# A change to a kernel

A Trainium2 kernel in raw Bass. Each change is traced through the code before it is run; then its result is given, and at the end why.

## The inputs

From the reference program:

~~~python
kernel_name = 'mk_xattn_ffn_d2_seqx_r8_cf6c20'
~~~

The reference program's inputs, by name, type and shape:

~~~text
x: float32 [2, 512, 128]
ctx_1024: float32 [2, 77, 128]
L0_xattn_Wqkv: float32 [384, 128]
L0_xattn_Wout: float32 [128, 128]
L0_xattn_b_out: float32 [128]
L0_xattn_Wgate: float32 [128, 128]
L0_xattn_b_gate: float32 [128]
L0_xattn_gamma: float32 [128]
L0_xattn_beta: float32 [128]
L0_ffn_Wg: float32 [128, 8]
L0_ffn_bg: float32 [8]
L0_ffn_W1: float32 [8, 128, 512]
L0_ffn_b1: float32 [8, 512]
L0_ffn_W2: float32 [8, 512, 128]
L0_ffn_b2: float32 [8, 128]
L1_xattn_W_Q: float32 [128, 128]
L1_xattn_b_Q: float32 [128]
L1_xattn_W_K: float32 [128, 128]
L1_xattn_b_K: float32 [128]
L1_xattn_W_V: float32 [128, 128]
L1_xattn_b_V: float32 [128]
L1_xattn_W_O: float32 [128, 128]
L1_xattn_b_O: float32 [128]
L1_ffn_router_w: float32 [8, 128]
L1_ffn_w1: float32 [8, 128, 512]
L1_ffn_w2: float32 [8, 512, 128]
~~~

## The kernel

This version passes the check below. Parts that the changes do not touch are left out, as marked.

~~~python
import numpy as np
import concourse.bass as bass
from concourse import mybir
from contextlib import ExitStack
B, T, D = 2, 512, 128
KV = 77
H, DH = 16, 8
P = 128
TILES = B * T // P
TB = T // P
KP = KV + 1
Q4 = 4
# ... lines 13 to 15 left out
ST = 3 * H // Q4 * DH
GT = 2
GROUPS = TILES // GT
GQ = GT * P
UG = H // Q4
UNITS = UG * GROUPS
AHEAD = 2
RING = 4
E, K2 = 8, 2
FF = 512
FC = FF // P
# ... lines 27 to 43 left out
C_IOTA = C_MASK + Q4
C_PAIR = C_IOTA + E
C_BROW = C_PAIR + TILES * K2
C_BCOL = C_BROW + TB * KP
# ... lines 48 to 59 left out
             dict(attended=5, residual=7, hidden=8, choose=10, slots=11)]
ACT_STEPS = [dict(projected3=4, tanh3=5, projected=5, tanh=7, copies=8, turned=9),
             dict(copies=9, turned=7)]
POOL_STEPS = [dict(deviation=10, residual=12, send=15),
# ... lines 64 to 73 stand in the diff
               [(-1, "tokens", 0), (-1, "keys", 0), (-1, "high", 0), (-1, "tokens", 1), (-1, "high", 1),
# ... lines 75 to 81 stand in the diff
                (-1, "stack", 0), (-1, "low", 2), (-1, "stack", 1), (0, "low", 3), (1, "stack", 2),
                (2, "stack", 3)]]
WEIGHT_TURNS = [[6, 7, 8, 9], [3, 4, 5, 6]]
def at_turn(queries, turn):
    return [(name, g) for when, name, g in queries if when == turn]
def due(steps, u):
    for name, delay in steps.items():
        g, rest = divmod(u - delay - (UG - 1), UG)
# ... lines 90 to 94 left out
def bias_factors():
    pos = np.arange(BN, dtype=np.float64)
    dist = np.abs(pos[None, :] - pos[:, None])
    bias = np.exp(-dist * 0.1) - dist * 0.05
    def weights(out):
        inv = BN / out
        at = (np.arange(out) + 0.5) * inv - 0.5
        w = np.maximum(0.0, 1.0 - np.abs(at[None, :] - np.arange(BN)[:, None]) / max(inv, 1.0))
        return w / w.sum(axis=0, keepdims=True)
    over_keys = bias @ weights(KV)
# ... lines 105 to 108 left out
def constants():
# ... lines 110 to 117 left out
    for t, (by_key, by_token) in enumerate(bias_factors()):
        for first in (0, LOW):
            c[first:first + NEAR, C_BROW + t * KP:C_BROW + t * KP + KV] = by_key
            c[first:first + NEAR, C_BCOL + t * P:C_BCOL + (t + 1) * P] = by_token
    part = np.arange(P)[:, None]
    own = np.where(part < ST, part // DH % Q4, part - ST)
    c[:, C_MASK:C_MASK + Q4] = own == np.arange(Q4)[None, :]
# ... lines 125 to 128 left out
def two_block_kernel(nc, x, ctx, consts, sq, cols, rows, wg, wr, w1b, w2b, w1d, w2d, out):
# ... lines 130 to 134 left out
    with ExitStack() as stack:
        def sb(name, shape, dt=F32):
            return stack.enter_context(nc.sbuf_tensor(name, shape, dt))
        def sem(name):
            return stack.enter_context(nc.semaphore(name))
# ... lines 140 to 143 left out
        col = sb("col", [P, V_END])
        row = sb("row", [P, R_END])
        router = sb("router", [P, 2, E])
        w1hi = sb("w1hi", [P, E, FF], F32R)
# ... lines 148 to 154 stand in the diff
        hidk = sb("hidk", [P, TILES, K2, ROW])
        hidb = sb("hidb", [P, TILES, D])
        pairu = sb("pairu", [P, E, SC], U32)
        xres = sb("xres", [P, TILES, D])
        hid = sb("hid", [P, TILES, D])
        base = sb("base", [P, TILES, D])
        norm = sb("norm", [P, TILES, D])
        ctxs = sb("ctxs", [KV, B, D])
        ctxn = sb("ctxn", [KV, B, D])
# ... lines 164 to 168 left out
        kinT = sb("kinT", [P, B, KV])
# ... lines 170 to 173 left out
        sel = sb("sel", [P, 2, UG, ST], F32R)
        kT = sb("kT", [P, B, KP])
        ropek = sb("ropek", [P, B, KV])
        khi = sb("khi", [P, B, KP], F32R)
        klo = sb("klo", [P, B, KP], F32R)
        krep = sb("krep", [ST, UG, B * KP])
        qst = sb("qst", [P, UG, B * T], F32R)
# ... lines 181 to 187 stand in the diff
        spare = sb("spare", [1, 4])
        one = sb("one", [1, P])
        attT = sb("attT", [P, B, T])
        numden = cst[:, 0:2 * GQ].rearrange("p (i t) -> p i t", i=2)
# ... lines 192 to 194 left out
        gbias = sb("gbias", [P, E])
        logit = sb("logit", [P, TILES, E])
        top = sb("top", [P, TILES, 8])
        topi = sb("topi", [P, TILES, 8], U32)
        topf = sb("topf", [P, TILES, K2])
        pick = sb("pick", [P, TILES, K2, E])
        picked = sb("picked", [P, TILES, E], BF16)
        ranked = sb("ranked", [P, TILES, K2, E])
        rank = sb("rank", [P, TILES, K2])
        slot = sb("slot", [P, TILES, K2])
        over = sb("over", [P, TILES, K2])
        slotu = sb("slotu", [P, TILES, K2], U32)
        wdif = sb("wdif", [P, TILES])
        wexp = sb("wexp", [P, TILES])
# ... lines 209 to 214 left out
        ye = probT[:].rearrange("p g h q -> p (g h q)")[:, 0:E * SC * D].rearrange("p (e c d) -> p e c d", e=E, c=SC)
        got = xe[:].rearrange("p e c d -> p (e c d)")[:, 0:TILES * K2 * D]\
            .rearrange("p (t k d) -> p t k d", t=TILES, k=K2)
        raw = hT[:].rearrange("p a f s -> p (a f s)").rearrange("p (n e f) -> p n e f", e=PIECE, f=FF)
        most = sb("most", [P, 1])
        mostu = sb("mostu", [P, 1], U32)
# ... lines 221 to 232 stand in the diff
        s_x = [sem(f"x_loaded{b}") for b in range(B)]
        s_sq = sem("square_weights_loaded")
        s_cst = sem("constants_loaded")
# ... lines 236 to 244 left out
        s_set = sem("constants_set")
        s_iset = sem("ident_steps")
# ... lines 247 to 265 left out
        s_qstA = sem("q_stack_half_ACT")
        s_qstD = sem("q_stack_half_DVE")
# ... lines 268 to 274 left out
        s_pkTsb = [sem(f"maxima_in_stack{m}") for m in range(2)]
# ... lines 276 to 280 left out
        s_nd = [sem(f"attended_in_sbuf{m}") for m in range(2)]
# ... lines 282 to 297 left out
        s_pick = [sem(f"picked{m}") for m in range(2)]
# ... lines 299 to 320 left out
        def place(u):
            g, j = divmod(u, UG)
            return g // (GROUPS // B), GQ * g, j
        def stacked(g, i):
            return (qst[0:ST, 2 * i:2 * i + 2, GQ * g:GQ * g + GQ],
                    ps[0:ST, STACK_BANKS[g] + i, :].rearrange("p (j t) -> p j t", j=2))
# ... lines 327 to 331 left out
        block = stack.enter_context(nc.Block())
        @block.sync
        def _(sp):
# ... lines 335 to 338 left out
            square = sq.rearrange("p (n d) -> p n d", d=D)
            sp.dma_start(sqw[:, 0:W_FIRST, :], square[:, 0:W_FIRST, :]).then_inc(s_sq, 16)
            sp.dma_start(sqw[:, W_FIRST:, :], square[:, W_FIRST:, :]).then_inc(s_rows, 16)
# ... lines 342 to 344 left out
            def blanks(m):
                for e in range(E):
                    sp.dma_start(sent[m][e * SLOT:(e + 1) * SLOT, :].rearrange("(c p) d -> p c d", p=P),
                                 blank[:]).then_inc(s_blank[m], 16)
                for n in range(TILES):
                    sp.dma_start(back[m][n * GQ:(n + 1) * GQ, :].rearrange("(c p) d -> p c d", p=P),
                                 blank[:, 0:K2, 0:D]).then_inc(s_blank[m], 16)
# ... lines 352 to 356 left out
            sp.wait_ge(s_set, 2)
# ... lines 358 to 389 left out
                sp.wait_ge(s_sum[1], GT * (g + 1))
                sp.dma_start(ot[:, GT * g:GT * g + GT, :], xres[:, GT * g:GT * g + GT, :]).then_inc(s_out, 16)
            sp.wait_ge(s_out, 16 * GROUPS)
# ... lines 393 to 399 stand in the diff
            pool.memset(vpad[:], 0.0).then_inc(s_iset, 1)
            pool.memset(one[:], 1.0).then_inc(s_iset, 1)
            pool.memset(sel[:].bitcast(F32), 0.0).then_inc(s_iset, 1)
# ... lines 403 to 410 stand in the diff
                ins.then_inc(s_pool, 1)
                pool.wait_ge(s_pool, step[0])
            count = [0]
            def deviations(var, parts=P):
                count[0] += 1
                pool.wait_ge(s_var, count[0])
                link(pool.tensor_scalar_add(vare[0:parts, var], mv[0:parts, var, 1], EPS))
# ... lines 418 to 433 left out
            def residual(g):
                pool.wait_ge(s_hid[1], g + 1)
                pool.tensor_tensor(base[:, of_group(g), :], xres[:, of_group(g), :], hidk[:, of_group(g), 0, 0:D],
                                   ALU.add).then_inc(s_base, 1)
# ... lines 438 to 468 left out
            def rotary_sum(g):
                pool.wait_ge(s_rope, g + 1)
                q = q32[:, g % 2, :]
                pool.tensor_tensor(q, q, ropeb[:, g % 2, :], ALU.add).then_inc(s_qsum, 1)
# ... lines 473 to 478 left out
            deviations(slice(0, B), KV)
            for b in range(B):
                deviations(of_batch(b))
            pool.affine_select(out=tri[:], in_=tri[:], compare_op=ALU.is_gt, fill=0.0, base=0,
                               pattern=[[1, P]], channel_multiplier=-1).then_inc(s_set, 1)
# ... lines 484 to 490 stand in the diff
            pool.tensor_copy(sel[:, 0, :, 2 * n:3 * n], blocks).then_inc(s_set, 1)
            for b in range(B):
                deviations(of_batch(b))
            for g in range(GROUPS):
                rotary_sum(g)
                low_queries(g)
            pool.wait_ge(s_rows, 64)
            pool.wait_ge(s_cst, 32)
            for b in range(B):
                s = of_batch(b)
                pool.tensor_tensor(base[:, s, :], xres[:, s, :], hid[:, s, :], ALU.add).then_inc(s_hbase, 1)
# ... lines 502 to 506 left out
            step[0] += 1
            pool.wait_ge(s_pool, step[0])
# ... lines 509 to 515 left out
        def _(act):
# ... lines 517 to 520 left out
            for b in range(B):
                own = cst[ST:ST + Q4, C_MASK:C_MASK + Q4].unsqueeze(1).unsqueeze(3).broadcast_to([Q4, UG, Q4, KP])
                act.activation(kst[ST:ST + Q4, b].rearrange("p (j q) k -> p j q k", j=UG), own, ACT.Identity)\
                   .then_inc(s_kones, 1)
            def high_weights(m, k):
                act.wait_ge(s_w1[k], 16 * (m + 1))
                act.copy(w1hi[:, PIECE * k:PIECE * k + PIECE, :], raw[:, k % RAWS]).then_inc(s_w1hi[m], 1)
            def load_table(func, n):
                act.activation(spare[0:1, n:n + 1], one[0:1, 0:1], func)
# ... lines 530 to 536 stand in the diff
                g, rest = divmod(u - AHEAD - 1, UG)
                if rest == UG - 1 and 0 <= g < GROUPS:
# ... lines 539 to 545 stand in the diff
                        act.wait_ge(s_pv[a], u - RING + 1)
                    act.activation(probT[0:KV, u % RING].rearrange("p (i q) t -> p i (q t)", i=2),
                                   ps[0:KV, BK:BK + 2, :], ACT.Exp).then_inc(s_exp[a], 1)
                if u + 1 < UNITS:
                    maxima(a, u + 1)
            def tanh(a, g):
                act.wait_ge(s_z, g + 1)
                act.activation(norm[:, GT * g:GT * g + GT, :], ps[:, BY, 0:GQ].rearrange("p (t d) -> p t d", t=GT),
                               ACT.Tanh, scale=0.5).then_inc(s_tanh, 1)
            def projected(a, g):
                act.wait_ge(s_yz, g + 1)
                act.activation(yT, ps[:, BY, 0:GQ], ACT.Identity, bias=col[:, V_BOUT:V_BOUT + 1]).then_inc(s_yT, 1)
            def copies(m, g):
                act.wait_ge(s_hid[m], g + 1)
                s = slice(GT * g, GT * g + GT)
                act.copy(hidk[:, s, 1, 0:D], hidk[:, s, 0, 0:D]).then_inc(s_hidk[m], 1)
            def turned(m, g):
                act.wait_ge(s_hTp[m], g + 1)
                b, at = divmod(g, GROUPS // B)
                act.copy(inT[:, b, GQ * at:GQ * at + GQ], ps[:, BR, 0:GQ]).then_inc(s_hTsb[m], 1)
# ... lines 566 to 569 left out
            def experts(m):
                act.wait_ge(s_w1lo[m], PIECES)
                for e in range(E):
                    for f in range(FC):
                        n = FC * e + f
                        act.wait_ge(s_up[m], n + 1)
                        if e >= 2:
                            act.wait_ge(s_down[m], e - 1)
                        bias = col[:, V_B1 + n:V_B1 + n + 1] if m == 0 else 0.0
                        act.activation(hT[:, e % 2, f, 0:CAP[m]], ps[:, 2 + n % 4, 0:CAP[m]], ACT.Silu,
# ... lines 580 to 586 stand in the diff
                b, at = divmod(g, GROUPS // B)
                dst = inT[:, b, GQ * at:GQ * at + GQ]
                if a == 0:
                    act.activation(dst, ps[:, tokens_bank(g), 0:GQ], ACT.Identity, scale=col[:, V_GAMMA:V_GAMMA + 1],
                                   bias=col[:, V_BETA:V_BETA + 1]).then_inc(s_inT, 1)
                else:
                    act.copy(dst, ps[:, tokens_bank(g), 0:GQ]).then_inc(s_inT, 1)
            def high_queries(a, g):
                if g >= 2:
                    act.wait_ge(s_qrep, GROUPS * a + g - 1)
                if a == 0:
                    act.wait_ge(s_qsum, g + 1)
                    act.copy(qhi[:, g % 2, :], q32[:, g % 2, :]).then_inc(s_qhi, 1)
                else:
                    act.wait_ge(s_q, GROUPS + g + 1)
                    act.activation(qhi[:, g % 2, :], ps[:, queries_bank(g), 0:GQ], ACT.Identity,
                                   bias=col[:, V_BQ:V_BQ + 1]).then_inc(s_qhi, 1)
            def stack_half(a, g):
                act.wait_ge(s_qrep, GROUPS * a + g + 1)
                act.copy(*stacked(g, 0)).then_inc(s_qstA, 1)
            def query_steps(a, turn):
                for name, g in at_turn(ACT_QUERIES[a], turn):
# ... lines 609 to 612 left out
                    elif name == "stack":
# ... lines 614 to 616 left out
            for a in range(2):
# ... lines 618 to 631 left out
                if a == 0:
                    with overflows(act):
                        for e in range(E):
                            for b in range(B):
                                n = B * e + b
                                for f in range(FC):
# ... lines 638 to 640 left out
                                    act.activation(overh[:, f, :], ps[:, f, :], ACT.Silu,
                                                   bias=col[:, V_B1 + FC * e + f:V_B1 + FC * e + f + 1])\
                                       .then_inc(s_osilu, 1)
        @block.vector
        def _(dve):
            order = {s_dve: 0, s_oorder: 0}
            def link(ins, on=s_dve):
                order[on] += 1
                ins.then_inc(on, 1)
                dve.wait_ge(on, order[on])
            def variances(src, n, at, parts=P):
                for k in range(n):
                    last = dve.bn_stats(stats[0:parts, at + k, :], src[:, k, :])
                link(last)
                for k in range(n):
                    last = dve.bn_aggr(mv[0:parts, at + k, :], stats[0:parts, at + k, :])
                last.then_inc(s_var, 1)
            group = [0]
            def normed(dst, src, n, at, parts=P):
                group[0] += 1
                dve.wait_ge(s_rstd, group[0])
                for k in range(n):
                    last = dve.tensor_scalar(dst[:, k, :], src[:, k, :], mv[0:parts, at + k, 0:1],
                                             rstd[0:parts, at + k:at + k + 1], ALU.subtract, ALU.mult)
                return last
            def attention(a, u):
                if u < UNITS:
                    dve.wait_ge(s_sc[a], u + 1)
                    s = ps[:, BS:BS + 2, 0:Q4 * KP].rearrange("p i (q k) -> p i q k", q=Q4)[:, :, :, 0:KV]
                    dve.tensor_reduce(peak[:, u % 2], s, AX.X, ALU.max, negate=True).then_inc(s_peak[a], 1)
            def rows_of(g):
                return slice(GT * g, GT * g + GT)
            def attended(a, g):
                dve.wait_ge(s_nd[a], g + 1)
                b, at = divmod(g, GROUPS // B)
                link(dve.reciprocal(rden, numden[:, 1]))
                dve.tensor_tensor(attT[:, b, GQ * at:GQ * at + GQ], numden[:, 0], rden, ALU.mult)\
                   .then_inc(s_att[a], 1)
            def projected(a, g):
# ... lines 680 to 683 left out
                dve.tensor_tensor(ytok[:, rows_of(g), :], ps[:, BY, GQ:2 * GQ].rearrange("p (t d) -> p t d", t=GT),
                                  hidb[:, rows_of(g), :], ALU.subtract).then_inc(s_yread, 1)
            def residual(a, g):
                s = rows_of(g)
                if a == 0:
                    dve.wait_ge(s_tanh, g + 1)
                    dve.wait_ge(s_yread, g + 1)
                    link(dve.scalar_tensor_tensor(out=ytok[:, s, :], in0=norm[:, s, :], scalar=1.0, in1=ytok[:, s, :],
                                                  op0=ALU.add, op1=ALU.mult))
                    link(dve.scalar_tensor_tensor(out=xres[:, s, :], in0=ytok[:, s, :], scalar=0.5, in1=base[:, s, :],
                                                  op0=ALU.mult, op1=ALU.add))
                else:
                    dve.wait_ge(s_yz, GROUPS + g + 1)
                    bo = row[:, R_BO:R_BO + D].unsqueeze(1).broadcast_to([P, GT, D])
                    dve.tensor_tensor(ytok[:, s, :], ps[:, BY, 0:GQ].rearrange("p (t d) -> p t d", t=GT), bo, ALU.add)\
                       .then_inc(s_yread, 1)
                    dve.wait_ge(s_yread, GROUPS + g + 1)
                    link(dve.tensor_tensor(xres[:, s, :], xres[:, s, :], ytok[:, s, :], ALU.add))
# ... lines 702 to 706 left out
            def choose(m, g):
                s = rows_of(g)
                dve.wait_ge(s_log[m], g + 1)
                lp = ps[:, BR, 0:GT * E].rearrange("p (t e) -> p t e", t=GT)
                if m == 0:
                    bg = gbias[:].unsqueeze(1).broadcast_to([P, GT, E])
                    link(dve.scalar_tensor_tensor(out=logit[:, s, :], in0=lp, scalar=GATE_DIV, in1=bg,
                                                  op0=ALU.mult, op1=ALU.add))
                else:
                    link(dve.tensor_copy(logit[:, s, :], lp))
                for t in range(GT * g, GT * g + GT):
                    last = dve.max(top[:, t, :], logit[:, t, :])
                link(last)
# ... lines 720 to 722 left out
                last.then_inc(s_dve, 1)
                dve.tensor_tensor(wdif[:, s], top[:, s, 1], top[:, s, 0], ALU.subtract).then_inc(s_dif[m], 1)
                dve.wait_ge(s_dve, order[s_dve])
                link(dve.tensor_copy(topf[:, s, :], topi[:, s, 0:K2]))
                iota = cst[:, C_IOTA:C_IOTA + E].unsqueeze(1).unsqueeze(1).broadcast_to([P, GT, K2, E])
                link(dve.tensor_tensor(pick[:, s], topf[:, s, :].unsqueeze(3).broadcast_to([P, GT, K2, E]), iota,
                                       ALU.is_equal))
                dve.tensor_tensor(picked[:, s, :], pick[:, s, 0, :], pick[:, s, 1, :], ALU.add).then_inc(s_pick[m], 1)
            def slots(m, g):
                s = rows_of(g)
                dve.wait_ge(s_rank[m], g + 1)
                rp = ps[:, BR, P:P + GT * E].rearrange("p (t e) -> p t e", t=GT)
                link(dve.tensor_tensor(ranked[:, s], pick[:, s], rp.unsqueeze(2).broadcast_to([P, GT, K2, E]), ALU.mult))
                link(dve.tensor_reduce(rank[:, s, :], ranked[:, s], AX.X, ALU.add))
                dve.tensor_scalar(over[:, s, :], rank[:, s, :], float(CAP[m]), float(NSLOT), ALU.is_ge, ALU.mult)
                link(dve.scalar_tensor_tensor(out=slot[:, s, :], in0=topf[:, s, :], scalar=float(SLOT),
                                              in1=rank[:, s, :], op0=ALU.mult, op1=ALU.add))
                dve.tensor_tensor(slotu[:, s, :], slot[:, s, :], over[:, s, :], ALU.add).then_inc(s_slot[m], 1)
                if m == 0 and g == GROUPS - 1:
                    link(dve.tensor_reduce(most[:], ps[:, BR, 2 * P:2 * P + E], AX.X, ALU.max))
                    dve.tensor_copy(mostu[:], most[:]).then_inc(s_most, 1)
            def keys_and_values(a):
                dve.wait_ge(s_kv, a + 1)
                kp = ps[:, 2, 0:B * KV].rearrange("p (b k) -> p b k", b=B)
                k = kT[:, :, 0:KV]
                if a == 0:
                    kr = ps[:, 2, 256:256 + B * KV].rearrange("p (b k) -> p b k", b=B)
                    cos = cst[:, C_COS:C_COS + KV].unsqueeze(1).broadcast_to([P, B, KV])
                    sin = cst[:, C_SIN:C_SIN + KV].unsqueeze(1).broadcast_to([P, B, KV])
                    link(dve.memset(kT[:, :, KV:KP], 0.0))
                    link(dve.scalar_tensor_tensor(out=k, in0=kp, scalar=SCALE, in1=cos, op0=ALU.mult, op1=ALU.mult))
                    link(dve.scalar_tensor_tensor(out=ropek[:], in0=kr, scalar=SCALE, in1=sin, op0=ALU.mult, op1=ALU.mult))
                    link(dve.tensor_tensor(k, k, ropek[:], ALU.add))
                else:
                    link(dve.tensor_scalar(k, kp, col[:, V_BK:V_BK + 1], SCALE, ALU.add, ALU.mult))
                link(dve.tensor_copy(khi[:], kT[:]))
                dve.tensor_tensor(klo[:], kT[:], khi[:].bitcast(F32), ALU.subtract).then_inc(s_ksplit, 1)
                if a == 0:
                    dve.wait_ge(s_iset, 6)
                for b in range(B):
                    v = ps[0:KV, 3, b * D:(b + 1) * D].rearrange("p (g j d) -> p g j d", g=4, j=4)
                    for j in range(4):
                        dst = vpad[:, b, j:H:4, DH * j:DH * j + DH]
                        if a == 0:
                            last = dve.tensor_copy(dst, v[:, :, j, :])
                        else:
                            bv = row[0:KV, R_BV:R_BV + D].rearrange("p (g j d) -> p g j d", g=4, j=4)
                            last = dve.tensor_tensor(dst, v[:, :, j, :], bv[:, :, j, :], ALU.add)
                last.then_inc(s_kvfree, 1)
            def stack_keys(a, b):
                dve.wait_ge(s_krepsb, a + 1)
                own = cst[0:ST, C_MASK:C_MASK + Q4].unsqueeze(1).unsqueeze(3).broadcast_to([ST, UG, Q4, KP])
                dve.tensor_tensor(kst[0:ST, b].rearrange("p (j q) k -> p j q k", j=UG),
                                  krep[:, :, b * KP:(b + 1) * KP].unsqueeze(2).broadcast_to([ST, UG, Q4, KP]), own,
                                  ALU.mult).then_inc(s_kvsb, 1)
            def next_context(m, g):
                if g == GROUPS - 1:
                    dve.wait_ge(s_ctxT, 2)
                    dve.tensor_copy(kinT[:], ps[:, BS, 0:B * KV].rearrange("p (b k) -> p b k", b=B)).then_inc(s_kin, 1)
# ... lines 782 to 791 left out
            def queries(g):
                at = GQ * (g % (GROUPS // B))
# ... lines 794 to 796 left out
                dve.tensor_tensor(q32[:, g % 2, :], ps[:, queries_bank(g), 0:GQ], cst[:, C_COS + at:C_COS + at + GQ], ALU.mult)
                dve.tensor_tensor(ropeb[:, g % 2, :], ps[:, queries_bank(g), GQ:2 * GQ], cst[:, C_SIN + at:C_SIN + at + GQ],
                                  ALU.mult).then_inc(s_rope, 1)
            def low_queries(g):
# ... lines 801 to 803 left out
                dve.scalar_tensor_tensor(out=qlo[:, g % 2, :], in0=ps[:, queries_bank(g), 0:GQ], scalar=col[:, V_BQ:V_BQ + 1],
                                         in1=qhi[:, g % 2, :].bitcast(F32), op0=ALU.add, op1=ALU.subtract)\
                   .then_inc(s_qlo, 1)
            def stack_half(a, g):
                dve.wait_ge(s_qrep, GROUPS * a + g + 1)
                dve.tensor_copy(*stacked(g, 1)).then_inc(s_qstD, 1)
            def experts(m):
# ... lines 811 to 819 left out
                def outputs(e):
# ... lines 821 to 823 left out
                    for c in range(SC):
                        n = chunk_rows(CAP[m], c)
                        src = ps[0:n, 6 + e % 2, c * P:(c + 1) * P]
                        if m == 0:
                            last = dve.tensor_tensor(ye[0:n, e, c, :], src, row[0:n, R_B2 + e * D:R_B2 + (e + 1) * D],
                                                     ALU.add)
                        else:
                            last = dve.tensor_copy(ye[0:n, e, c, :], src)
                    last.then_inc(s_ye[m], 1)
                def weights():
                    dve.wait_ge(s_wexp[m], 1)
                    link(dve.tensor_scalar(wden[:], wexp[:], 1.0, None, ALU.add))
                    link(dve.reciprocal(wtok[:, :, 0], wden[:]))
                    link(dve.tensor_tensor(wtok[:, :, 1], wexp[:], wtok[:, :, 0], ALU.mult))
# ... lines 838 to 844 left out
            def combine(m, g):
                src = xres if m == 0 else base
# ... lines 847 to 850 left out
                for t in tiles:
                    last = dve.scalar_tensor_tensor(out=norm[:, t, :], in0=got[:, t, 0, :], scalar=wtok[:, t, 0:1],
                                                    in1=src[:, t, :], op0=ALU.mult, op1=ALU.add)
                link(last)
                for t in tiles:
                    dve.scalar_tensor_tensor(out=xres[:, t, :], in0=got[:, t, 1, :], scalar=wtok[:, t, 1:2],
                                             in1=norm[:, t, :], op0=ALU.mult, op1=ALU.add).then_inc(s_sum[m], 1)
# ... lines 858 to 863 left out
            def bias_parts():
                dve.wait_ge(s_cstb, 16)
                by_key = cst[:, C_BROW:C_BROW + TB * KP].rearrange("p (t k) -> p t k", t=TB)
# ... lines 867 to 871 left out
            variances(ctxs[:], B, 0, KV)
            normed(ctxn[:], ctxs[:], B, 0, KV).then_inc(s_ctxn, 1)
# ... lines 874 to 884 left out
            dve.tensor_scalar(kinT[:], ps[:, 0, 0:B * KV].rearrange("p (b k) -> p b k", b=B),
                              col[:, V_GAMMA:V_GAMMA + 1], col[:, V_BETA:V_BETA + 1], ALU.mult, ALU.add)\
# ... lines 887 to 892 left out
            def query_steps(a, turn):
                for name, g in at_turn(DVE_QUERIES[a], turn):
# ... lines 895 to 898 left out
                    elif name == "rotated":
                        queries(g)
                    elif name == "low":
                        low_queries(g)
                    elif name == "stack":
# ... lines 904 to 910 left out
            link(dve.tensor_scalar(gbias[:], row[:, R_BG:R_BG + E], GATE_DIV, None, ALU.mult))
# ... lines 912 to 917 left out
            with overflows(dve):
                link(dve.tensor_tensor(ranked[:], pick[:], over[:].unsqueeze(3).broadcast_to([P, TILES, K2, E]),
                                       ALU.mult), s_oorder)
                link(dve.tensor_tensor(ranked[:], ranked[:], wtok[:].unsqueeze(3).broadcast_to([P, TILES, K2, E]),
                                       ALU.mult), s_oorder)
                link(dve.tensor_tensor(wover[:], ranked[:, :, 0, :], ranked[:, :, 1, :], ALU.add), s_oorder)
                link(dve.tensor_scalar(wover[:], wover[:], 1.0 / NSLOT, None, ALU.mult), s_oorder)
                for e in range(E):
                    b2 = row[:, R_B2 + e * D:R_B2 + (e + 1) * D].unsqueeze(1).broadcast_to([P, TB, D])
                    for b in range(B):
                        dve.wait_ge(s_odown, B * e + b + 1)
                        y = ytok[:, 0:TB, :]
                        dve.tensor_tensor(y, ps[:, 4, :].rearrange("p (t d) -> p t d", t=TB), b2, ALU.add)\
                           .then_inc(s_osum, 1)
                        dve.wait_ge(s_osum, B * e + b + 1)
                        for k in range(TB):
                            t = TB * b + k
                            last = dve.scalar_tensor_tensor(out=xres[:, t, :], in0=y[:, k, :], scalar=wover[:, t, e:e + 1],
                                                            in1=xres[:, t, :], op0=ALU.mult, op1=ALU.add)
                        link(last, s_oorder)
# ... lines 938 to 944 left out
            for g in range(GROUPS):
                combine(1, g)
        @block.tensor
# ... lines 948 to 954 stand in the diff
                                     start=True, stop=True, is_transpose=True)
                return last
            def scores(a, u):
                b, at, j = place(u)
                if j == 0:
                    pe.wait_ge(s_qstA, GROUPS * a + u // UG + 1)
                    pe.wait_ge(s_qstD, GROUPS * a + u // UG + 1)
# ... lines 962 to 965 left out
                for i in range(GT):
                    last = pe.matmul(ps[:, BS + i, 0:Q4 * KP], qst[0:ST, j, at + i * P:at + (i + 1) * P],
                                     kst[0:ST, b, Q4 * j:Q4 * j + Q4, :].rearrange("p q k -> p (q k)"),
                                     start=True, stop=True)
                last.then_inc(s_sc[a], 1)
# ... lines 971 to 978 stand in the diff
                pe.wait_ge(s_pkTsb[a], u + 1)
                if u == 0:
                    pe.wait_ge(s_qstA, GROUPS * a + 2)
                    pe.wait_ge(s_qstD, GROUPS * a + 2)
# ... lines 983 to 986 left out
                for q in range(Q4):
                    last = pe.matmul(ps[0:KP, BK + q // 2, GQ * (q % 2):GQ * (q % 2) + GQ],
                                     kst[0:ST + Q4, b, Q4 * j + q, :], qst[0:ST + Q4, j, at:at + GQ],
                                     start=True, stop=(a == 1))
                    for i in range(GT if a == 0 else 0):
                        t = (at // P + i) % TB
                        o = GQ * (q % 2) + i * P
                        last = pe.matmul(ps[0:KP, BK + q // 2, o:o + P], bkey[0:LOW + NEAR, t, :],
                                         btok[0:LOW + NEAR, t, :], start=False, stop=(i == GT - 1))
                last.then_inc(s_st[a], 1)
            def attend(a, u):
                b, at, j = place(u)
                pe.wait_ge(s_exp[a], u + 1)
                if u == 0:
                    pe.wait_ge(s_qstA, GROUPS * (a + 1))
                    pe.wait_ge(s_qstD, GROUPS * (a + 1))
# ... lines 1003 to 1013 stand in the diff
                if g >= 1:
                    pe.wait_ge(s_tanh if a == 0 else s_yread, g if a == 0 else GROUPS + g)
                b, at = divmod(g, GROUPS // B)
                q0 = GQ * at
                if a == 0:
                    pe.matmul(ps[:, BY, 0:GQ], weight("out0"), attT[:, b, q0:q0 + GQ], start=True, stop=True)
                for k in range(GT):
                    o = (GQ if a == 0 else 0) + k * D
                    last = pe.matmul(ps[:, BY, o:o + D], attT[:, b, q0 + k * P:q0 + (k + 1) * P],
                                     weight("out0" if a == 0 else "o1"), start=True, stop=True)
                last.then_inc(s_yz, 1)
            def gate(a, g):
                pe.wait_ge(s_yT, g + 1)
                pe.wait_ge(s_yread, g + 1)
                for k in range(GT):
                    z = ps[:, BY, k * D:(k + 1) * D]
# ... lines 1030 to 1032 left out
            def turn(m, g):
# ... lines 1034 to 1038 left out
                transposed(BR, lambda k: hidk[:, GT * g + k, 0, 0:D], GT).then_inc(s_hTp[m], 1)
            def logits(m, g):
                pe.wait_ge(s_hTsb[m], g + 1)
                b, at = divmod(g, GROUPS // B)
                for k in range(GT):
                    q0 = GQ * at + k * P
                    last = pe.matmul(ps[:, BR, k * E:(k + 1) * E], inT[:, b, q0:q0 + P], router[:, m, :],
                                     start=True, stop=True)
                last.then_inc(s_log[m], 1)
            def ranks(m, g):
                pe.wait_ge(s_pick[m], g + 1)
                for k in range(GT):
                    t = GT * g + k
                    for s in range(t + 1):
                        last = pe.matmul(ps[:, BR, P + k * E:P + (k + 1) * E], tri[:] if s == t else ones[:],
                                         picked[:, s, :], start=(s == 0), stop=(s == t))
                if m == 0 and g == GROUPS - 1:
                    for t in range(TILES):
                        last = pe.matmul(ps[:, BR, 2 * P:2 * P + E], ones[:], picked[:, t, :],
                                         start=(t == 0), stop=(t == TILES - 1))
                last.then_inc(s_rank[m], 1)
            def project_kv(a):
                pe.wait_ge(s_kin, a + 1)
                names = (("k0", 0), ("k0p", 256)) if a == 0 else (("k1", 0),)
                for name, at in names:
                    pe.matmul(ps[:, 2, at:at + B * KV], weight(name), kinT[:].rearrange("p b k -> p (b k)"),
                              start=True, stop=True)
                for b in range(B):
                    last = pe.matmul(ps[0:KV, 3, b * D:(b + 1) * D], kinT[:, b, :], weight(f"v{a}"),
                                     start=True, stop=True)
                last.then_inc(s_kv, 1)
            def stack_k(a):
                pe.wait_ge(s_ksplit, a + 1)
# ... lines 1072 to 1078 stand in the diff
            def next_context(m, g):
                if g == GROUPS - 1:
                    pe.wait_ge(s_peak[0], UNITS)
                    transposed(BS, lambda k: ctxs[:, k, :], B, KV).then_inc(s_ctxT, 1)
# ... lines 1083 to 1086 left out
            def next_keys(m, g):
                if g == GROUPS - 1:
                    pe.wait_ge(s_nd[0], GROUPS)
                    stack_k(1)
            steps = dict(project=project, gate=gate, turn=turn, logits=logits, ranks=ranks, next_context=next_context,
                         next_parts=next_parts, next_keys=next_keys)
            def stack_q(a, g):
# ... lines 1094 to 1099 stand in the diff
                                         part[:, g % 2, :], start=(i == 0), stop=(i == 1))
                last.then_inc(s_qrep, 1)
            def tokens_in(a, g):
                pe.wait_ge(s_norm, g // (GROUPS // B) + 1 if a == 0 else B + g + 1)
# ... lines 1104 to 1108 left out
            def project_q(a, g):
                b, at = divmod(g, GROUPS // B)
                q = inT[:, b, GQ * at:GQ * at + GQ]
# ... lines 1112 to 1118 left out
            def query_steps(a, turn):
                for name, g in at_turn(PE_QUERIES[a], turn):
                    if name == "tokens":
                        tokens_in(a, g)
                    elif name == "queries":
# ... lines 1124 to 1149 left out
            def experts(m):
# ... lines 1151 to 1157 left out
                def rows_in(e):
# ... lines 1159 to 1161 left out
                    for c in range(SC):
                        n = chunk_rows(EVEN[m], c)
                        last = pe.matmul(ps[:, e % 2, c * P:c * P + n], xe[0:n, e, c, 0:D], ident[0:n, 0:n],
                                         start=True, stop=True, is_transpose=True)
                    last.then_inc(s_xT[m], 1)
                def up(e):
                    pe.wait_ge(s_xTsb[m], e + 1)
                    for f in range(FC):
# ... lines 1170 to 1173 left out
                        for i, (w, x) in enumerate(parts):
# ... lines 1175 to 1196 left out
                        down(e - 1)
            pe.wait_ge(s_set, 3)
            pe.wait_ge(s_ctxn, 1)
            transposed(0, lambda k: ctxn[:, k, :], B, KV).then_inc(s_ctxT, 1)
            warm_up(WARM_START)
            pe.wait_ge(s_sq, 16)
            project_kv(0)
            pe.wait_ge(s_set, 11)
            pe.wait_ge(s_kones, B)
            pe.wait_ge(s_iset, 8)
            pe.wait_ge(s_rows, 64)
            attention(0)
            experts(0)
            pe.wait_ge(s_ye[0], E)
            with overflows(pe):
                for e in range(E):
                    for b in range(B):
                        n = B * e + b
                        for f in range(FC):
                            if n >= 1:
                                pe.wait_ge(s_osilu, FC * (n - 1) + f + 1)
                            for i, w in enumerate((w1hi, w1lo)):
# ... lines 1219 to 1235 left out
def grouped(w):
    return w.reshape(-1, Q4, H // Q4, DH).transpose(0, 2, 1, 3).reshape(-1, D)
def kernel(x, ctx_1024, L0_xattn_Wqkv, L0_xattn_Wout, L0_xattn_b_out, L0_xattn_Wgate, L0_xattn_b_gate,
# ... lines 1239 to 1246 left out
    square = [grouped(wq), grouped(partner(wq)), grouped(wk), grouped(partner(wk)), wv, a["L0_xattn_Wout"].T, a["L0_xattn_Wgate"].T,
# ... lines 1248 to 1257 left out
    arrays = {
        "x": a["x"], "ctx": a["ctx_1024"], "consts": constants(), "square": np.concatenate(square, axis=1),
# ... lines 1260 to 1271 left out
~~~

## The check

Each version is built for the chip and then run in the instruction-level simulator with its race detector on. The run must end, and the outputs must be finite and agree with the reference within bounds. A version can fail by a data race, a semaphore race, a deadlock, NaN or inf, wrong values, a read of memory that it has not written, or a refusal by the build. The simulator fills memory that was never written with NaN and refuses most reads of bytes that still belong to an earlier tile. The race detector takes semaphore waits and drains, with what follows from them, as order. Queue order serves between TensorE's matmuls and transposes, except in the row-tile case below; on another engine it does not order a compute instruction's write after an earlier compute instruction's read, whatever the distance. It also counts as data races, when nothing orders them, two engines on one PSUM bank and 32-partition quadrant, reads included; two matmuls from different row tiles of one tiling mode into one bank and quadrant; and two Pool instructions in which different Q7 cores both read or both write the same 16 partitions, the cores being counted from each operand's start partition. A wait on an engine's compute instruction covers its earlier compute instructions. Most reads of SBUF or PSUM bytes last written under another tensor's name are refused, padding included.

## Change 1, to the kernel above

~~~diff
--- before.py
+++ after.py
@@ -64,10 +64,10 @@
               dict(deviation=5, residual=7, send=10)]
 PE_QUERIES = [[(-1, "tokens", 0), (-1, "queries", 0), (-1, "keys", 0), (-1, "tokens", 1), (-1, "tokens", 2),
                (-1, "queries", 1), (-1, "stack", 0), (-1, "queries", 2), (-1, "tokens", 3), (-1, "stack", 1),
-               (0, "queries", 3), (1, "stack", 2), (2, "stack", 3)],
+               (0, "queries", 3), (1, "stack", 2), (3, "stack", 3)],
               [(-1, "tokens", 0), (-1, "queries", 0), (-1, "tokens", 1), (-1, "tokens", 2), (-1, "queries", 1),
                (-1, "stack", 0), (-1, "tokens", 3), (-1, "queries", 2), (-1, "stack", 1), (0, "queries", 3),
-               (1, "stack", 2), (2, "stack", 3)]]
+               (1, "stack", 2), (3, "stack", 3)]]
 ACT_QUERIES = [[(-1, "tokens", 0), (-1, "keys", 0), (-1, "tokens", 1), (-1, "high", 0), (-1, "tokens", 2),
                 (-1, "high", 1), (-1, "stack", 0), (-1, "tokens", 3), (-1, "high", 2), (-1, "stack", 1),
                 (0, "high", 3), (1, "stack", 2), (2, "stack", 3)],
@@ -75,7 +75,7 @@
                 (-1, "tokens", 2), (-1, "stack", 0), (-1, "tokens", 3), (-1, "high", 2), (-1, "stack", 1),
                 (0, "high", 3), (1, "stack", 2), (2, "stack", 3)]]
 DVE_QUERIES = [[(-1, "rotated", 0), (-1, "keys", 0), (-1, "rotated", 1), (-1, "stack", 0), (-1, "rotated", 2),
-                (-1, "bias", 0), (-1, "stack", 1), (0, "rotated", 3), (1, "stack", 2), (1, "stack", 3),
+                (-1, "bias", 0), (-1, "stack", 1), (0, "rotated", 3), (1, "stack", 2), (2, "stack", 3),
                 (3, "keys", 1)],
                [(-1, "sum", 0), (-1, "sum", 1), (-1, "norm", 0), (-1, "sum", 2), (-1, "norm", 1),
                 (-1, "sum", 3), (-1, "norm", 2), (-1, "norm", 3), (-1, "low", 0), (-1, "low", 1),
@@ -148,7 +148,8 @@
         w1lo = sb("w1lo", [P, E, FF], F32R)
         w2 = sb("w2", [P, E, FC, D])
         blank = sb("blank", [P, SC, ROW])
-        ident = sb("ident", [P, P])
+        identr = sb("identr", [P, P], F32R)
+        ident = identr[:].bitcast(F32)
         tri = sb("tri", [P, P], BF16)
         ones = sb("ones", [P, P], BF16)
         power = sb("power", [P, TILES])
@@ -181,7 +182,7 @@
         kst = sb("kst", [P, B, H, KP], F32R)
         vpad = sb("vpad", [KV, B, H, 32])
         onepad = sb("onepad", [KV, 4, 32])
-        peak = sb("peak", [P, 2, GT, Q4])
+        peak = sb("peak", [P, 2, GT, Q4], F32R)
         probT = sb("probT", [P, RING, Q4, GQ])
         bkey = sb("bkey", [P, TB, KP], F32R)
         btok = sb("btok", [P, TB, P], F32R)
@@ -221,12 +222,12 @@
         wover = sb("wover", [P, TILES, E])
         overh = hT[:].rearrange("p a f s -> p (a f s)")[:, 0:FC * T].rearrange("p (f t) -> p f t", f=FC)
         ps = stack.enter_context(nc.psum_tensor("ps", [P, 8, 512], F32))
-        BS, BK, BNUM, BDEN, BY, BR = 0, 2, 4, 5, 6, 7
-        STACK_BANKS = [BS, BK, BY, BNUM]
+        BS, BK, BND, BMX, BY, BR = 0, 2, 4, 5, 6, 7
+        STACK_BANKS = [BS, BK, BY, BY]
         def tokens_bank(g):
-            return (BR, BNUM)[g % 2]
+            return (BR, BND)[g % 2]
         def queries_bank(g):
-            return (BY, BDEN)[g % 2]
+            return (BY, BMX, BY, BND)[g]
         def weight(name):
             return sqw[:, W_NAMES.index(name), :]
         s_ctx = sem("ctx_loaded")
@@ -393,7 +394,8 @@
         @block.gpsimd
         def _(pool):
             pool.memset(power[:], -0.5).then_inc(s_iset, 1)
-            pool.memset(ident[:], 0.0).then_inc(s_iset, 1)
+            square = attT[:, 0, 0:P]
+            pool.memset(square, 0.0).then_inc(s_iset, 1)
             pool.memset(tri[:], 1.0).then_inc(s_iset, 1)
             pool.memset(ones[:], 1.0).then_inc(s_iset, 1)
             pool.memset(onepad[:], 0.0).then_inc(s_iset, 1)
@@ -403,8 +405,10 @@
             pool.memset(blank[:, :, 0:D], 0.0).then_inc(s_set, 1)
             pool.memset(blank[:, :, D:ROW], float(NPAIR)).then_inc(s_set, 1)
             pool.wait_ge(s_iset, 8)
-            pool.affine_select(out=ident[:], in_=ident[:], compare_op=ALU.not_equal, fill=1.0, base=0,
-                               pattern=[[-1, P]], channel_multiplier=1).then_inc(s_set, 1)
+            pool.affine_select(out=square, in_=square, compare_op=ALU.not_equal, fill=1.0, base=0,
+                               pattern=[[-1, P]], channel_multiplier=1).then_inc(s_iset, 1)
+            pool.wait_ge(s_iset, 9)
+            pool.tensor_copy(identr[:], square).then_inc(s_set, 1)
             step = [0]
             def link(ins):
                 step[0] += 1
@@ -484,7 +488,7 @@
             for j in range(4):
                 pool.memset(onepad[:, j, DH * j:DH * j + DH], 1.0).then_inc(s_set, 1)
             pool.wait_ge(s_set, 3)
-            blocks = ident[:].rearrange("p (j c) -> p j c", j=UG)
+            blocks = ident.rearrange("p (j c) -> p j c", j=UG)
             n = ST // 3
             pool.tensor_copy(sel[:, 0, :, 0:n], blocks).then_inc(s_set, 1)
             pool.tensor_copy(sel[:, 1, :, n:2 * n], blocks).then_inc(s_set, 1)
@@ -530,7 +534,8 @@
             def maxima(a, u):
                 b, at, j = place(u)
                 act.wait_ge(s_pkT[a], u + 1)
-                act.copy(qst[ST:ST + Q4, j, at:at + GQ], ps[ST:ST + Q4, BK + u % 2, 0:GQ]).then_inc(s_pkTsb[a], 1)
+                act.copy(qst[ST:ST + Q4, j, at:at + GQ], ps[0:Q4, BMX, GQ * (u % 2):GQ * (u % 2) + GQ])\
+                   .then_inc(s_pkTsb[a], 1)
             def attention(a, u):
                 if u == 0:
                     maxima(a, 0)
@@ -539,7 +544,7 @@
                     act.wait_ge(s_pv[a], UG * (g + 1))
                     if g >= 1:
                         act.wait_ge(s_att[a], g)
-                    act.copy(numden, ps[:, BNUM:BDEN + 1, 0:GQ]).then_inc(s_nd[a], 1)
+                    act.copy(numden, ps[:, BND, :].rearrange("p (i t) -> p i t", i=2)).then_inc(s_nd[a], 1)
                 if u < UNITS:
                     act.wait_ge(s_st[a], u + 1)
                     if u >= RING:
@@ -580,7 +585,7 @@
                                        bias=bias).then_inc(s_silu[m], 1)
             def keys_out(a):
                 act.wait_ge(s_krep, a + 1)
-                rep = ps[0:ST, BNUM:BNUM + 2, :].rearrange("p i (j c) -> p (i j) c", j=2)
+                rep = ps[0:ST, BND:BND + 2, :].rearrange("p i (j c) -> p (i j) c", j=2)
                 act.copy(krep[:], rep[:, :, 0:B * KP]).then_inc(s_krepsb, 1)
             def attention_input(a, g):
                 act.wait_ge(s_inTp, GROUPS * a + g + 1)
@@ -948,7 +953,7 @@
         def _(pe):
             def warm_up(n, bank=BR):
                 for _ in range(n):
-                    pe.matmul(ps[:, bank, 0:GQ], ident[:], blank[:, 0:2, 0:D], start=True, stop=True)
+                    pe.matmul(ps[:, bank, 0:GQ], ident, blank[:, 0:2, 0:D], start=True, stop=True)
             def transposed(bank, src, n, parts=P):
                 for k in range(n):
                     last = pe.matmul(ps[:, bank, k * parts:(k + 1) * parts], src(k), ident[0:parts, 0:parts],
@@ -971,8 +976,8 @@
             def maxima(a, u):
                 pe.wait_ge(s_peak[a], u + 1)
                 for i in range(GT):
-                    last = pe.matmul(ps[ST:ST + Q4, BK + u % 2, i * P:(i + 1) * P], peak[:, u % 2, i, :], ident[:],
-                                     start=True, stop=True)
+                    at = GQ * (u % 2) + i * P
+                    last = pe.matmul(ps[0:Q4, BMX, at:at + P], peak[:, u % 2, i, :], identr[:], start=True, stop=True)
                 last.then_inc(s_pkT[a], 1)
             def shifted_scores(a, u):
                 b, at, j = place(u)
@@ -1003,11 +1008,12 @@
                     pe.wait_ge(s_kvfree, a + 1)
                 if j == 0 and u >= UG:
                     pe.wait_ge(s_nd[a], u // UG)
-                for bank in (BNUM, BDEN):
+                for den in range(2):
                     for q in range(Q4):
-                        w = vpad[:, b, Q4 * q + j, :] if bank == BNUM else onepad[:, j, :]
-                        last = pe.matmul(ps[32 * q:32 * q + 32, bank, 0:GQ], w, probT[0:KV, u % RING, q, :],
-                                         start=(j == 0), stop=(j == UG - 1))
+                        w = onepad[:, j, :] if den else vpad[:, b, Q4 * q + j, :]
+                        last = pe.matmul(ps[32 * q:32 * q + 32, BND, den * GQ:den * GQ + GQ], w,
+                                         probT[0:KV, u % RING, q, :], start=(j == 0 and not den), stop=(j == UG - 1),
+                                         skip_group_check=True)
                 last.then_inc(s_pv[a], 1)
             def project(a, g):
                 pe.wait_ge(s_att[a], g + 1)
@@ -1072,7 +1078,7 @@
                 n = ST // 3
                 for j in range(UG):
                     for i, part in enumerate((khi, khi, klo)):
-                        last = pe.matmul(ps[n * i:n * i + n, BNUM + j // 2, 256 * (j % 2):256 * (j % 2) + B * KP],
+                        last = pe.matmul(ps[n * i:n * i + n, BND + j // 2, 256 * (j % 2):256 * (j % 2) + B * KP],
                                          ident[:, n * j:n * j + n], part[:].bitcast(F32).rearrange("p b k -> p (b k)"),
                                          start=True, stop=True)
                 last.then_inc(s_krep, 1)
@@ -1094,6 +1100,9 @@
                 pe.wait_ge(s_qlo, GROUPS * a + g + 1)
                 if a == 0 and g == 1:
                     pe.wait_ge(s_kvfree, 1)
+                if g == 3:
+                    pe.wait_ge(s_qstA, GROUPS * a + 3)
+                    pe.wait_ge(s_qstD, GROUPS * a + 3)
                 for j in range(UG):
                     for i, part in enumerate((qhi, qlo)):
                         last = pe.matmul(ps[0:ST, STACK_BANKS[g] + j // 2, GQ * (j % 2):GQ * (j % 2) + GQ], sel[:, i, j, :],
~~~

### Trace

1. The hunks, in order.
   - `PE_QUERIES`: stack 3 moves from turn 2 to turn 3 in both layers.
   - `DVE_QUERIES[0]`: stack 3 moves from turn 1 to turn 2. `ACT_QUERIES` keeps it at turn 2.
   - `identr` is a new F32R tensor, and `ident` becomes its F32 view.
   - `peak` becomes F32R.
   - Banks: BND=4, BMX=5. `STACK_BANKS` becomes 0,2,6,6 and `queries_bank` becomes 6,5,6,4.
   - Pool builds the identity in `attT[:, 0, 0:P]` and copies it to `identr`. `s_iset` gains a ninth increment.
   - `blocks`, `warm_up`: `ident[:]` becomes `ident`.
   - ACT `maxima` reads partitions 0:4 of bank 5. The `numden` copy reads bank 4 only. `keys_out` is a rename.
   - PE `maxima` writes bank 5 with F32R operands.
   - `attend` packs numerator and denominator into bank 4.
   - `stack_k` is a rename. `stack_q` gains waits on `s_qstA` and `s_qstD` for g=3.

2. Identity setup. The memset of `square` is one of the first eight `s_iset` increments. `pool.wait_ge(s_iset, 8)` precedes the `affine_select`, which raises it to 9, and `pool.wait_ge(s_iset, 9)` precedes the copy. Can the ninth increment satisfy the printed waits for 6 or 8 early? No: it is issued only after Pool has seen 8. `s_set` still gets two blank memsets and then one increment for the finished identity, so a wait for 3 means `identr` is written. The new copy's Pool operands are SBUF on the same partitions, and the wait between the two covers the Q7 cores.

3. Is `attT` overwritten while Pool uses it? DVE writes it in `attended` after `s_nd`. That follows ACT's wait on `s_pv`, which follows PE work issued after `pe.wait_ge(s_set, 3)`. The chain covers the Pool copy, and the race closes. `attT` is fully written before `project` reads each range. Readers of `ident` see the bytes under `identr`'s own name, through a bitcast. The values 0 and 1 survive F32R.

4. Operands of the new `maxima`. Stationary is `peak[:, u % 2, i, :]`, [128,4] F32R. Moving is `identr`, [128,128] F32R. Output is [4,128] at partition 0 of bank 5. For u=0 the columns are 0:128 and 128:256; for u=1, 256:384 and 384:512; u=15 uses the upper half again. All fit 512. The Trainium skill's PSUM page says float32r matmuls force the full column group. The old output at partition 96 would have been doubtful with that dtype; partition 0 is not. ACT writes `qst[96:100]` from PSUM partitions 0:4. Both starts are quadrant starts and the counts are equal.

5. Rounded peaks: does precision suffer? The maxima were already copied into `qst`, an F32R tensor. The same shift enters the numerator and denominator for a query and head, so it cancels. `tensor_reduce` with `ALU.max` accumulates no sum, although its output is now F32R; a builder objection remains a small risk.

6. Bits in bank 4. For j=0, den=0, q=0..3, each matmul has start=True on partitions 32q..32q+31 and clears the whole bank in that quadrant. For j=0, den=1, start is False: columns 256:512 have clear bits and are overwritten. For j=1..3 both halves add. For the next group, `pe.wait_ge(s_nd[a], u // UG)` precedes the new clear. No clear comes between a group's partial sums. The quadrants differ by q, so the four starts do not disturb each other. `numden` takes bank 4 as two 256-column pieces, in numerator, denominator order. This closes correctly.

7. Earlier users of bank 5. `project_q(1)` writes it, and its DVE readers are earlier in the DVE queue than `peak(0)`. `maxima(0)` waits on `s_peak`, which covers earlier DVE instructions. In layer 1 the ACT `high` read leads to `qlo(1)`, which subtracts it. Query group 3 used bank 5 at turn 0; it now uses bank 4, so it does not meet `maxima`. `stack_k(1)` writes banks 4 and 5 after `s_nd[0]` reaches 4. ACT's last `numden` copy is queued after its `maxima(15)`, so both banks are free.

8. Bank 4 before `attend(0)`. Query 3 is read there. `stack_q(3)` waits on `s_qlo`, derived from those reads, and `attend(0)` waits for `s_qstA` and `s_qstD` at 4(a+1). Closed.

9. Banks 6 and 7 are used by stack 2 and then stack 3. ACT reads bank 6 (i=0) and DVE reads bank 7 (i=1). PE's new waits at 4a+3 mean both stack 2 copies are finished. Later `project(0)` writes bank 6 only after attention, behind `attend(0)`'s wait for all stacks. Closed.

10. Does stack 3 at PE turn 3 deadlock? The PE `attention` driver is left out. Suppose query steps follow `attention(a, u)` on DVE. The old DVE order was then peak(1), stack 2, stack 3, peak(2). For the passing code to run, PE's turn-2 queries had to precede `maxima(2)`. `attend(0)` needs stack 3. Likely `attend(0)` follows PE `maxima(3)`, which by the same period follows the turn-3 queries. Moving stack 3 to turn 3 keeps it ahead of `attend(0)`.

11. The new wait needs ACT stack 2, which follows ACT exp(0) and maxima(1). It is met if PE `maxima(1)` and `shifted_scores(0)` precede the turn-3 queries. `maxima(1)` within turn 2 fits that, and explains the shift by a turn. DVE stack 3 moved behind peak(2). ACT stack 3 at turn 2 waits for PE turn 3. No cycle is established from the printed lines, but the placement is not fully visible.

12. Does PE `maxima(u+1)` meet ACT's read for u in bank 5, quadrant 0? Column halves do not help: the Trainium skill's PSUM page makes the bank and quadrant the unit. PE `maxima` waits only on `s_peak[a]`. `shifted_scores(u)` waits for `s_pkTsb[a] >= u+1`, so PE order shifted(u), maxima(u+1) closes it; the opposite order would race. That order stands in the left-out driver. ACT's printed order, exp(u) then maxima(u+1), fits the safe order without proving it.

13. Reuse of `peak[:, u % 2]`, `qst` rows and `probT` is unchanged by the bank moves.

14. Forecast: no fault follows from the printed lines. The riskiest access is PE's `maxima` write to bank 5, closed by `pe.wait_ge(s_pkTsb[a], u + 1)` when the previous `shifted_scores` comes first. The ranked remaining risks are that bank conflict, a turn-order deadlock from the added stack waits, and then a builder objection to F32R operands. A pass is the likelier result.

Verdict before the run: it passes the check (chance of passing: 71 in 100).

### Result

The version passed the check. It also gave the right result on a Trainium2 chip.

## Why change 1 passed

A near version was refused by the build:

~~~text
AssertionError: ran out of SBUF while allocating tensor most (dt.float32[128, 1]); need 4B, have 0B (base=229344, top=229344)
  line 1279, in kernel: two_block_kernel(nc, *args, out)
  line 221, in two_block_kernel: most = sb("most", [P, 1])
  line 137, in sb: return stack.enter_context(nc.sbuf_tensor(name, shape, dt))
~~~

From that version to this one (the hunks that bear on the fault; 15 others are left out):

~~~diff
--- before.py
+++ after.py
@@ -149,6 +149,6 @@
         w2 = sb("w2", [P, E, FC, D])
         blank = sb("blank", [P, SC, ROW])
-        ident = sb("ident", [P, P])
         identr = sb("identr", [P, P], F32R)
+        ident = identr[:].bitcast(F32)
         tri = sb("tri", [P, P], BF16)
         ones = sb("ones", [P, P], BF16)
@@ -201,5 +201,4 @@
         pick = sb("pick", [P, TILES, K2, E])
         picked = sb("picked", [P, TILES, E], BF16)
-        before = sb("before", [P, TILES, E], BF16)
         ranked = sb("ranked", [P, TILES, K2, E])
         rank = sb("rank", [P, TILES, K2])
@@ -396,5 +395,6 @@
         def _(pool):
             pool.memset(power[:], -0.5).then_inc(s_iset, 1)
-            pool.memset(ident[:], 0.0).then_inc(s_iset, 1)
+            square = attT[:, 0, 0:P]
+            pool.memset(square, 0.0).then_inc(s_iset, 1)
             pool.memset(tri[:], 1.0).then_inc(s_iset, 1)
             pool.memset(ones[:], 1.0).then_inc(s_iset, 1)
@@ -406,6 +406,8 @@
             pool.memset(blank[:, :, D:ROW], float(NPAIR)).then_inc(s_set, 1)
             pool.wait_ge(s_iset, 8)
-            pool.affine_select(out=ident[:], in_=ident[:], compare_op=ALU.not_equal, fill=1.0, base=0,
-                               pattern=[[-1, P]], channel_multiplier=1).then_inc(s_set, 1)
+            pool.affine_select(out=square, in_=square, compare_op=ALU.not_equal, fill=1.0, base=0,
+                               pattern=[[-1, P]], channel_multiplier=1).then_inc(s_iset, 1)
+            pool.wait_ge(s_iset, 9)
+            pool.tensor_copy(identr[:], square).then_inc(s_set, 1)
             step = [0]
             def link(ins):
~~~

Change 1 needs an F32R identity for the `maxima` matmul, and the place it could most easily break is SBUF space. `identr = sb("identr", [P, P], F32R)` takes 512 B per partition, but `ident = identr[:].bitcast(F32)` takes none, so the allocation equals that of the kernel before the change.

The near version kept `ident` and `identr` as separate tensors and also had `before`, 8·8·2 = 128 B: 640 B more by shape. The allocator's message reports 0 B left at `most`, which needs 4 B. `most`, `mostu` and `wover` ask for 4 + 4 + 256 = 264 B, so dropping `before` alone would likely not have sufficed (not run). Sharing the identity adds 512 B of room. The deciding rule, that all named tensors held at the same time (here all of them, in one `ExitStack`) must fit, comes from the message.

Sharing also needs a place to build the identity. Pool uses `square = attT[:, 0, 0:P]`, already allocated, and `pool.wait_ge(s_iset, 9)` orders the `affine_select` before `tensor_copy(identr[:], square)`. DVE first writes `attT` behind PE's `pe.wait_ge(s_set, 3)`.

The near version stopped in the build, so its run tests none of the bank or semaphore orders. This version passed the simulator and separately gave the right result on a chip.

The trace in hindsight. The forecast rested on steps 2 to 9: step 3 closes the borrowed `attT` bytes, and step 6 closes the single `start` per quadrant in bank 4. SBUF space, the near version's fault, was never tested; step 1 notes `ident` as a view of `identr` but does not draw the zero growth from it.

Steps 10 and 11 rest on the left-out PE driver and infer its turn order; step 12 leaves the order of `shifted_scores(u)` and `maxima(u+1)` open. The pass settles these for the checker: no deadlock and no reported conflict on bank 5. It also settles step 5's doubt about an F32R `peak` from `tensor_reduce`: the build accepted it.

To carry over. When a change adds a second-dtype copy of a constant in a kernel whose SBUF is nearly full, check whether it is a new allocation or a bitcast view, then check that the scratch used to build it is free until the copy has read it.
